# A change to a kernel

A Trainium2 kernel in Tile. Each change is traced through the code before it is run; then its result is given, and at the end why.

## The inputs

From the reference program:

~~~python
kernel_name = 'mk_flamingo_gated_d2_seqx_r4_c6ae40'
~~~

The reference program's inputs, by name, type and shape:

~~~text
x: float32 [16, 128, 512]
ctx_512: float32 [16, 128, 128]
g_xattn: float32 [2]
g_ffn: float32 [2]
L0_xattn_Wq: float32 [2048, 512]
L0_xattn_w_kc_q: float32 [16, 128, 384]
L0_xattn_w_kc_kv: float32 [16, 128, 128]
L0_xattn_W_qr: float32 [16, 384, 64]
L0_xattn_W_kr: float32 [16, 128, 64]
L0_xattn_Wo: float32 [512, 2048]
L0_ffn_Wr: float32 [512, 8]
L0_ffn_br: float32 [8]
L0_ffn_W1: float32 [512, 2048]
L0_ffn_b1: float32 [2048]
L0_ffn_W2: float32 [2048, 512]
L0_ffn_b2: float32 [512]
L0_ffn_A1: float32 [8, 16, 512]
L0_ffn_B1: float32 [8, 2048, 16]
L0_ffn_A2: float32 [8, 16, 2048]
L0_ffn_B2: float32 [8, 512, 16]
L1_xattn_Wq: float32 [512, 512]
L1_xattn_Wkv_expand: float32 [1024, 128]
L1_xattn_Wout: float32 [512, 512]
L1_ffn_U: float32 [8, 512, 64]
L1_ffn_V: float32 [8, 64, 512]
L1_ffn_W1: float32 [512, 512]
L1_ffn_b1: float32 [512]
L1_ffn_W2: float32 [512, 8]
L1_ffn_b2: float32 [8]
~~~

## The kernel

This version passes the check below. Parts that the changes do not touch are left out, as marked.

~~~python
from contextlib import ExitStack
import concourse.bass as bass
import concourse.tile as tile
from concourse import mybir
from concourse.bass import ts
from concourse.masks import make_causal_mask, make_identity
from concourse._compat import with_exitstack
F32 = mybir.dt.float32
AF = mybir.ActivationFunctionType
ALU = mybir.AluOpType
AX = mybir.AxisListType
PSUM = bass.MemoryType.PSUM
P = 128
NB = 16
D = 512
ND = D // P
GB = 4
NG = NB // GB
GT = GB * P
H = 16
NPAIR = H // 2
R = 64
QC = 3
FF = 2048
NF = FF // P
E = 8
ER = 16
# ... lines 28 to 33 stand in the diff
@with_exitstack
# ... lines 35 to 41 stand in the diff
    m_vT, m_uT, m_w1, m_b1, m_w2, m_b2,
    out,
):
    nc = tc.nc
    const = ctx.enter_context(tc.tile_pool(name="const", bufs=1))
    xp = ctx.enter_context(tc.tile_pool(name="xp", bufs=1))
    wp = ctx.enter_context(tc.tile_pool(name="wp", bufs=1))
    lnp = ctx.enter_context(tc.tile_pool(name="lnp", bufs=2))
    ps_mm = ctx.enter_context(tc.tile_pool(name="ps_mm", bufs=4, space=PSUM))
    ps_tr = ctx.enter_context(tc.tile_pool(name="ps_tr", bufs=2, space=PSUM))
    ps_acc = ctx.enter_context(tc.tile_pool(name="ps_acc", bufs=2, space=PSUM))
    def mm_tile(name):
        return ps_mm.tile([P, 512], F32, tag="mm", name=name)
    def tr_tile(name):
        return ps_tr.tile([P, 512], F32, tag="tr", name=name)
    def acc_tile(name):
        return ps_acc.tile([P, 512], F32, tag="acc", name=name)
    flip = [0]
    def evacuate(dst, src):
        flip[0] ^= 1
        if flip[0]:
            nc.vector.tensor_copy(dst, src)
        else:
            nc.scalar.copy(dst, src)
    ident = const.tile([P, P], F32, name="ident")
    make_identity(nc, ident)
    causal = const.tile([P, P], F32, name="causal")
    make_causal_mask(nc, causal, mask_val=MASKED)
    eps_t = const.tile([P, 1], F32, name="eps_t")
    nc.gpsimd.memset(eps_t, EPS)
    order = const.tile([P, E], F32, name="order")
    for e in range(E):
        nc.gpsimd.memset(order[:, e : e + 1], float(E - e))
    xt = []
    for b in range(NB):
        t = xp.tile([P, D], F32, tag=f"x{b}", name=f"x{b}")
        xt.append(t)
# ... lines 79 to 94 stand in the diff
        n = f"{layer}_{g}"
        xnT = lnp.tile([P, ND, GT], F32, tag="xnT", name=f"xnT_{n}", bufs=1)
        mv = lnp.tile([P, GB, 2], F32, tag="mv", name=f"mv_{n}")
        for i in range(GB):
            st = lnp.tile([P, 6], F32, tag="st", name=f"st_{n}_{i}")
            nc.vector.bn_stats(st, xt[g * GB + i])
            nc.vector.bn_aggr(mv[:, i, :], st)
        rstd = lnp.tile([P, GB], F32, tag="rstd", name=f"rstd_{n}")
        nc.scalar.activation(rstd, mv[:, :, 1], AF.Sqrt, bias=eps_t)
        nc.vector.reciprocal(rstd, rstd)
        for i in range(GB):
            xn = lnp.tile([P, D], F32, tag="xn", name=f"xn_{n}_{i}")
            nc.vector.tensor_scalar(
                xn, xt[g * GB + i], mv[:, i, 0:1], rstd[:, i : i + 1],
                ALU.subtract, ALU.mult,
            )
            tr = tr_tile(f"xtr_{n}_{i}")
            for c in range(ND):
# ... lines 113 to 118 stand in the diff
        nmx = small.tile([P, 4], F32, tag="nmx", name=f"nmx_{n}")
        nc.vector.tensor_reduce(
            nmx, src.rearrange("p (i l) -> p i l", l=P), AX.X, ALU.max, negate=True
        )
        den = small.tile([P, 4], F32, tag="den", name=f"den_{n}")
        for i in range(4):
            nc.scalar.activation(
                dst[:, ts(i, P)], src[:, ts(i, P)], AF.Exp,
                bias=nmx[:, i : i + 1], accum_out=den[:, i : i + 1],
            )
        rden = small.tile([P, 4], F32, tag="rden", name=f"rden_{n}")
        nc.vector.reciprocal(rden, den)
        d3 = dst.rearrange("p (i l) -> p i l", l=P)
        nc.gpsimd.tensor_tensor(
# ... lines 133 to 138 stand in the diff
                out=kv, in_=kvc[g * GB : (g + 1) * GB].rearrange("b l d -> l b d")
            )
            return kv
        def rope(g, kv):
            kvr = ap.tile([P, GB, P], F32, tag="kvr", name=f"kvr_{g}", bufs=1)
            rot = ap.tile([P, GB, P], F32, tag="e", name=f"rot_{g}", bufs=3)
            half = P // 2
            cos_b = cos_sb.unsqueeze(1).to_broadcast([P, GB, P])
            nc.gpsimd.tensor_tensor(kvr, kv, cos_b, ALU.mult)
            for lo, hi in ((0, half), (half, 0)):
                nc.gpsimd.tensor_tensor(
                    rot[:, :, lo : lo + half], kv[:, :, hi : hi + half],
                    sin_sb[:, lo : lo + half].unsqueeze(1).to_broadcast([P, GB, half]),
                    ALU.mult,
                )
            nc.gpsimd.tensor_tensor(
                kvr[:, :, :half], kvr[:, :, :half], rot[:, :, :half], ALU.subtract
            )
            nc.gpsimd.tensor_tensor(
                kvr[:, :, half:], kvr[:, :, half:], rot[:, :, half:], ALU.add
            )
            tr = tr_tile(f"kvtr_{g}")
            for i in range(GB):
                nc.tensor.transpose(tr[:, ts(i, P)], kvr[:, i, :], ident)
            kvT = ap.tile([P, GT], F32, tag="kv", name=f"kvT_{g}", bufs=1)
            evacuate(kvT, tr)
            return kvr, kvT
        def key(g, p, kvT):
            k_ps = mm_tile(f"k_ps{g}_{p}")
            nc.tensor.matmul(k_ps, wkr_sb[:, ts(p, P)], kvT, start=True, stop=True)
            k_p = ap.tile([P, GT], F32, tag=f"k{p}", name=f"k_{g}_{p}", bufs=1)
            evacuate(k_p, k_ps)
            return k_p
        def query(g, p, xnT):
            q_ps = mm_tile(f"q_ps{g}_{p}")
            for c in range(ND):
                nc.tensor.matmul(
                    q_ps, fq[:, c, ts(p, P)], xnT[:, c, :],
                    start=(c == 0), stop=(c == ND - 1),
                )
            q_p = ap.tile([P, GT], F32, tag=f"q{p}", name=f"q_{g}_{p}", bufs=1)
            evacuate(q_p, q_ps)
# ... lines 181 to 183 left out
        with tc.tile_pool(name="fold", bufs=3, side="right") as fp:
            kv_0 = load_kv(0)
            for b in range(GB):
                nc.scalar.dma_start(out=xt[b], in_=x[b])
            loaded = []
            def load_pair(p):
                wq_p = fp.tile([P, 2, D], F32, tag="wq", name=f"wq_{p}")
                wcq_p = fp.tile([P, 2, QC, P], F32, tag="wcq", name=f"wcq_{p}")
                wqr_p = fp.tile([P, 2, QC, R], F32, tag="wqr", name=f"wqr_{p}")
                hs = slice(2 * p, 2 * p + 2)
                nc.sync.dma_start(
                    out=wcq_p, in_=wcqT[hs].rearrange("h (p c) k -> p h c k", c=QC)
                )
                nc.sync.dma_start(
                    out=wqr_p, in_=wqr[hs].rearrange("h (p c) r -> p h c r", c=QC)
# ... lines 199 to 203 left out
                loaded.append((wq_p, wcq_p, wqr_p))
            load_pair(0)
            nc.scalar.dma_start(out=cos_sb, in_=cos_t)
            nc.scalar.dma_start(out=sin_sb, in_=sin_t)
            nc.scalar.dma_start(out=wkr_sb, in_=wkr)
            nc.scalar.dma_start(out=gates[:, 0:2], in_=g_x.partition_broadcast(P))
            nc.scalar.dma_start(out=gates[:, 2:4], in_=g_f.partition_broadcast(P))
            nc.scalar.activation(gates, gates, AF.Tanh)
            def fold_first(p):
                _, wcq_p, wqr_p = loaded[p]
                m_sb = fp.tile([P, 2, R], F32, tag="m", name=f"m_{p}")
                for j in range(2):
                    m_ps = mm_tile(f"m_ps{p}_{j}")
# ... lines 217 to 221 left out
                    nc.vector.tensor_copy(m_sb[:, j, :], m_ps[:, ts(j, R)])
                return m_sb
            def fold_second(p, m_sb):
                wq_p = loaded[p][0]
                for j in range(2):
                    f_ps = mm_tile(f"f_ps{p}_{j}")
                    for c in range(ND):
                        nc.tensor.matmul(
                            f_ps[:, ts(c, P)], wq_p[:, j, ts(c, P)], m_sb,
                            start=True, stop=True,
                        )
                    nc.scalar.copy(
                        fq[:, :, ts(2 * p + j, R)],
                        f_ps.rearrange("p (c r) -> p c r", r=P)[:, :, ts(j, R)],
# ... lines 236 to 238 left out
            m_next = fold_first(0)
            kvr_0, kvT_0 = rope(0, kv_0)
            for p in range(NPAIR):
                m_now = m_next
                if p + 3 < NPAIR:
                    load_pair(p + 3)
                if p + 1 < NPAIR:
                    m_next = fold_first(p + 1)
                fold_second(p, m_now)
                k_0.append(key(0, p, kvT_0))
                if p == 0:
                    xnT_0 = layernorm_T("a0", 0)
                q_0.append(query(0, p, xnT_0))
            for p in range(NPAIR):
                wckv_p = fp.tile([P, 2, P], F32, tag="wckv", name=f"wckv_{p}", bufs=4)
                nc.sync.dma_start(
                    out=wckv_p, in_=wckv[2 * p : 2 * p + 2].rearrange("h k d -> k h d")
                )
                wo_p = fp.tile([P, 2, D], F32, tag="wo", name=f"wo_{p}", bufs=4)
                nc.sync.dma_start(
                    out=wo_p,
                    in_=woT[2 * p * P : (2 * p + 2) * P, :].rearrange("(h p) d -> p h d", p=P),
                )
                for j in range(2):
                    o_ps = mm_tile(f"o_ps{p}_{j}")
                    nc.tensor.matmul(
                        o_ps, wckv_p[:, j, :], wo_p[:, j, :], start=True, stop=True
                    )
# ... lines 267 to 273 stand in the diff
        nc.sync.dma_start(out=a1_sb, in_=f_a1T.rearrange("(c p) r -> p c r", p=P))
        b1_sb = wf.tile([P, FF], F32, name="b1_sb")
        nc.sync.dma_start(out=b1_sb, in_=f_b1T)
        a2_sb = wf.tile([P, NF, E * ER], F32, name="a2_sb")
        nc.sync.dma_start(out=a2_sb, in_=f_a2T.rearrange("(c p) r -> p c r", p=P))
        b2_sb = wf.tile([P, D], F32, name="b2_sb")
        nc.sync.dma_start(out=b2_sb, in_=f_b2T)
# ... lines 281 to 288 stand in the diff
            if g == 0:
                kvr, k_r, q_r = kvr_0, k_0, q_0
            else:
                kvr, kvT = rope(g, load_kv(g))
                xnT = layernorm_T("a0", g)
                k_r, q_r = [], []
                for p in range(NPAIR):
                    k_r.append(key(g, p, kvT))
                    q_r.append(query(g, p, xnT))
            def attend(i, hf):
                scores = [mm_tile(f"s_ps{g}_{i}_{hf}_{j}") for j in range(2)]
                for n in range(4):
                    p = 4 * hf + n
                    for j in range(2):
                        rows = slice(j * R, (j + 1) * R)
                        nc.tensor.matmul(
                            scores[j][:, ts(n, P)],
                            q_r[p][rows, ts(i, P)], k_r[p][rows, ts(i, P)],
                            start=True, stop=True,
                        )
                es = []
                for j in range(2):
                    n = f"{g}_{i}_{hf}_{j}"
                    e = ap.tile([P, 4 * P], F32, tag="e", name=f"e_{n}", bufs=3)
                    exp_normalised(sp, scores[j], e, f"a0_{n}")
                    es.append(e)
                return es
            def gather(i, hf, es):
                cx = []
                for j in range(2):
                    n = f"{g}_{i}_{hf}_{j}"
                    tr = tr_tile(f"etr_{n}")
                    for m in range(4):
                        nc.tensor.transpose(tr[:, ts(m, P)], es[j][:, ts(m, P)], ident)
                    eT = ap.tile([P, 4 * P], F32, tag="eT", name=f"eT_{n}")
                    evacuate(eT, tr)
                    c_ps = acc_tile(f"c_ps{n}")
                    nc.tensor.matmul(c_ps, kvr[:, i, :], eT, start=True, stop=True)
                    c_sb = ap.tile(
                        [P, 4 * P], F32, tag=f"c{hf}{j}", name=f"c_{n}", bufs=1
                    )
                    evacuate(c_sb, c_ps)
                    cx.append(c_sb)
                return cx
            steps = [(i, hf) for i in range(GB) for hf in range(2)]
            ahead, cx = attend(*steps[0]), {}
            for s, (i, hf) in enumerate(steps):
                now = ahead
                if s + 1 < len(steps):
                    ahead = attend(*steps[s + 1])
                cx[hf] = gather(i, hf, now)
                if hf == 0:
                    continue
                o_ps = mm_tile(f"y_ps{g}_{i}")
                for h in range(H):
                    nc.tensor.matmul(
                        o_ps, cx[h // 8][h % 2][:, ts(h % 8 // 2, P)], fo[:, h, :],
                        start=(h == 0), stop=(h == H - 1),
                    )
                residual(g * GB + i, o_ps, gate_x[0])
    w2_sb = wp.tile([P, NF, D], F32, tag="w32a", name="w2_sb")
    for s in range(2):
        rows = slice(s * FF // 2, (s + 1) * FF // 2)
        nc.sync.dma_start(
            out=w2_sb[:, s * NF // 2 : (s + 1) * NF // 2, :],
            in_=f_w2[rows].rearrange("(c p) d -> p c d", p=P),
        )
    aqo_sb = wp.tile([P, 2 * ND, D], F32, tag="w16", name="aqo_sb")
    nc.sync.dma_start(out=aqo_sb[:, :ND, :], in_=a_wqT.rearrange("(c p) d -> p c d", p=P))
    nc.sync.dma_start(out=aqo_sb[:, ND:, :], in_=a_woT.rearrange("(c p) d -> p c d", p=P))
    akv_sb = wp.tile([P, 2 * D], F32, tag="w4", name="akv_sb")
    nc.sync.dma_start(out=akv_sb, in_=a_wkvT)
    with tc.tile_pool(name="f0", bufs=1) as fp, tc.tile_pool(name="f0t", bufs=4) as tp, \
            tc.tile_pool(name="f0s", bufs=1) as sp:
        for g in range(NG):
            xnT = layernorm_T("f0", g)
            r_ps = mm_tile(f"r_ps{g}")
            for i in range(GB):
                for c in range(ND):
                    nc.tensor.matmul(
                        r_ps[:, ts(i, E)], xnT[:, c, ts(i, P)], wr_sb[:, c, :],
                        start=(c == 0), stop=(c == ND - 1),
                    )
            def small(name, w=E):
                shape = [P, GB, w] if w > 1 else [P, GB]
                return sp.tile(shape, F32, tag=name, name=f"{name}_{g}")
            def per_token(v):
                return v.unsqueeze(2).to_broadcast([P, GB, E])
            pr = small("pr")
            nc.vector.tensor_tensor(
                pr, r_ps[:, : GB * E].rearrange("p (i e) -> p i e", e=E),
                br_sb.unsqueeze(1).to_broadcast([P, GB, E]), ALU.add,
# ... lines 381 to 383 left out
            nc.vector.tensor_tensor(pr, pr, per_token(top), ALU.subtract)
            nc.scalar.activation(pr, pr, AF.Exp)
            tot = small("tot", 1)
            nc.vector.tensor_reduce(tot, pr, AX.X, ALU.add)
            nc.vector.reciprocal(tot, tot)
            nc.vector.tensor_tensor(pr, pr, per_token(tot), ALU.mult)
            w_k, sel_k = [], []
            for k in range(2):
# ... lines 392 to 395 left out
                nc.vector.tensor_tensor(
                    sel, sel, order.unsqueeze(1).to_broadcast([P, GB, E]), ALU.mult
# ... lines 398 to 401 left out
                if k == 0:
                    nc.vector.scalar_tensor_tensor(pr, sel, -4.0, pr, ALU.mult, ALU.add)
                w_k.append(w)
                sel_k.append(sel)
            wsum = small("wsum", 1)
            nc.vector.tensor_tensor(wsum, w_k[0], w_k[1], ALU.add)
            selT, wT = [], []
            for k in range(2):
                for what, dst in (("sel", selT), ("w", wT)):
                    wide = tp.tile([P, GB * E, ER], F32, tag="t", name=f"{what}x_{g}_{k}")
                    if what == "sel":
                        src = sel_k[k].rearrange("p i e -> p (i e)")
                        nc.gpsimd.tensor_copy(
                            wide, src.unsqueeze(2).to_broadcast([P, GB * E, ER])
                        )
                    else:
                        nc.gpsimd.tensor_copy(
                            wide.rearrange("p (i e) r -> p i (e r)", e=E),
                            w_k[k].unsqueeze(2).to_broadcast([P, GB, P]),
                        )
                    wide = wide.rearrange("p (i e) r -> p i (e r)", e=E)
                    tr = tr_tile(f"{what}tr_{g}_{k}")
                    for i in range(GB):
                        nc.tensor.transpose(tr[:, ts(i, P)], wide[:, i, :], ident)
                    t = fp.tile([P, GT], F32, tag=f"{what}T{k}", name=f"{what}T_{g}_{k}")
                    evacuate(t, tr)
                    dst.append(t)
            t_ps = mm_tile(f"t_ps{g}")
            for c in range(ND):
                nc.tensor.matmul(
                    t_ps, a1_sb[:, c, :], xnT[:, c, :], start=(c == 0), stop=(c == ND - 1)
                )
            t1 = []
            for k in range(2):
                t = fp.tile([P, GT], F32, tag=f"t1_{k}", name=f"t1_{g}_{k}")
                nc.vector.scalar_tensor_tensor(
                    t, t_ps, LORA_SCALE, selT[k], ALU.mult, ALU.mult
                )
                t1.append(t)
            t2_ps = [acc_tile(f"t2_ps{g}_{k}") for k in range(2)]
            mix = []
            def up(f):
                h_ps = mm_tile(f"h_ps{g}_{f}")
                for c in range(ND):
                    nc.tensor.matmul(
                        h_ps, w1_sb[:, c, ts(f, P)], xnT[:, c, :],
                        start=(c == 0), stop=(c == ND - 1),
                    )
                base = tp.tile([P, GT], F32, tag="t", name=f"base_{g}_{f}")
                nc.scalar.activation(
                    base, h_ps, AF.Identity, bias=bias1_sb[:, f : f + 1]
                )
                act = []
                for k in range(2):
                    l_ps = mm_tile(f"l_ps{g}_{f}_{k}")
                    nc.tensor.matmul(
                        l_ps, b1_sb[:, ts(f, P)], t1[k], start=True, stop=True
                    )
                    a = tp.tile([P, GT], F32, tag="t", name=f"a_{g}_{f}_{k}")
                    nc.vector.tensor_tensor(a, l_ps, base, ALU.add)
                    nc.scalar.activation(a, a, AF.Gelu_apprx_tanh)
                    nc.vector.tensor_tensor(a, a, wT[k], ALU.mult)
                    act.append(a)
                m = fp.tile([P, GT], F32, tag=f"mix{f}", name=f"mix_{g}_{f}")
                nc.gpsimd.tensor_tensor(m, act[0], act[1], ALU.add)
                mix.append(m)
                return act
            def adapt(f, act):
                for k in range(2):
                    nc.tensor.matmul(
                        t2_ps[k], a2_sb[:, f, :], act[k],
                        start=(f == 0), stop=(f == NF - 1),
                    )
            for f in range(NF):
                adapt(f, up(f))
            t2 = []
            for k in range(2):
                t = tp.tile([P, GT], F32, tag="t", name=f"t2_{g}_{k}")
                nc.vector.scalar_tensor_tensor(
                    t, t2_ps[k], LORA_SCALE, selT[k], ALU.mult, ALU.mult
                )
                t2.append(t)
            nc.gpsimd.tensor_tensor(t2[0], t2[0], t2[1], ALU.add)
            for i in range(GB):
                y_ps = mm_tile(f"fy_ps{g}_{i}")
                for f in range(NF):
                    nc.tensor.matmul(
                        y_ps, mix[f][:, ts(i, P)], w2_sb[:, f, :],
                        start=(f == 0), stop=False,
                    )
                nc.tensor.matmul(
                    y_ps, t2[0][:, ts(i, P)], b2_sb, start=False, stop=True
                )
                y = tp.tile([P, D], F32, tag="t", name=f"fy_{g}_{i}")
                nc.vector.scalar_tensor_tensor(
# ... lines 497 to 659 stand in the diff
        np.float32(10000.0), np.arange(0, P, 2, dtype=np.float32) / np.float32(P)
    )
    freqs = np.arange(P, dtype=np.float32)[:, None] * inv.astype(np.float32)[None, :]
    sin = np.repeat(np.sin(freqs), 2, axis=-1).astype(np.float32)
    cos = np.repeat(np.cos(freqs), 2, axis=-1).astype(np.float32)
    return sin, cos
def kernel(**inputs):
    import numpy as np
    import concourse.bacc as bacc
    from concourse.bass_utils import run_bass_kernel_spmd as run
    a = {k: np.asarray(v) for k, v in inputs.items()}
    sin, cos = _rope_tables()
# ... lines 672 to 677 stand in the diff
        "wcqT": a["L0_xattn_w_kc_q"].transpose(0, 2, 1),
        "wqr": a["L0_xattn_W_qr"],
        "wckv": a["L0_xattn_w_kc_kv"],
        "woT": a["L0_xattn_Wo"].T,
        "wkr": a["L0_xattn_W_kr"].transpose(1, 0, 2).reshape(P, H * R),
        "sin_t": sin,
        "cos_t": cos,
        "f_wr": a["L0_ffn_Wr"],
        "f_br": a["L0_ffn_br"],
        "f_w1": a["L0_ffn_W1"],
        "f_b1": a["L0_ffn_b1"],
        "f_w2": a["L0_ffn_W2"],
        "f_b2": a["L0_ffn_b2"],
        "f_a1T": a["L0_ffn_A1"].reshape(E * ER, D).T,
        "f_b1T": a["L0_ffn_B1"].transpose(0, 2, 1).reshape(E * ER, FF),
        "f_a2T": a["L0_ffn_A2"].reshape(E * ER, FF).T,
        "f_b2T": a["L0_ffn_B2"].transpose(0, 2, 1).reshape(E * ER, D),
        "a_wqT": a["L1_xattn_Wq"].T,
        "a_wkvT": a["L1_xattn_Wkv_expand"].T,
        "a_woT": a["L1_xattn_Wout"].T,
        "m_vT": a["L1_ffn_V"].reshape(K2 * R2, D).T,
        "m_uT": a["L1_ffn_U"].transpose(0, 2, 1).reshape(K2 * R2, D),
        "m_w1": a["L1_ffn_W1"],
        "m_b1": a["L1_ffn_b1"],
        "m_w2": a["L1_ffn_W2"],
        "m_b2": a["L1_ffn_b2"],
    }
    nc = bacc.Bacc("TRN2", target_bir_lowering=False, num_devices=1)
    sent, aps = {}, []
    for name, v in arrays.items():
        v = np.ascontiguousarray(v)
        sent[f"in_{name}"] = v
        aps.append(
            nc.dram_tensor(
# ... lines 712 to 714 left out
    aps.append(nc.dram_tensor("out_0", (NB, P, D), F32, kind="ExternalOutput").ap())
# ... lines 716 to 719 left out
~~~

## The check

Each version is built for the chip and then run in the instruction-level simulator with its race detector on. The run must end, and the outputs must be finite and agree with the reference within bounds. A version can fail by a data race, a semaphore race, a deadlock, NaN or inf, wrong values, a read of memory that it has not written, or a refusal by the build. The simulator fills memory that was never written with NaN and refuses most reads of bytes that still belong to an earlier tile. Tile gives a tile its slot at its first write; tiles of one tag take their slots in the order in which the code first writes them, while other ready work may be reordered; a deadlock over slots is found when the kernel is built. The race detector takes semaphore waits and drains, with what follows from them, as order. Queue order serves between TensorE's matmuls and transposes, except in the row-tile case below; on another engine it does not order a compute instruction's write after an earlier compute instruction's read, whatever the distance. It also counts as data races, when nothing orders them, two engines on one PSUM bank and 32-partition quadrant, reads included; two matmuls from different row tiles of one tiling mode into one bank and quadrant; and two Pool instructions in which different Q7 cores both read or both write the same 16 partitions, the cores being counted from each operand's start partition. A wait on an engine's compute instruction covers its earlier compute instructions. Most reads of SBUF or PSUM bytes last written under another tensor's name are refused, padding included.

## Change 1, to the kernel above

~~~diff
--- before.py
+++ after.py
@@ -28,6 +28,9 @@
 LORA_SCALE = 2.0
 HD = 32
 K2 = 8
+BK = 32
+NK = P // BK
+AHEAD = 2
 R2 = 64
 EPS = 1e-5
 MASKED = -3.4028234663852886e38
@@ -35,7 +38,7 @@
 def kernel_body(
     ctx: ExitStack,
     tc: tile.TileContext,
-    x, kvc, g_x, g_f,
+    x, kvc, kvcT, g_x, g_f,
     wq, wcqT, wqr, wckv, woT, wkr, sin_t, cos_t,
     f_wr, f_br, f_w1, f_b1, f_w2, f_b2, f_a1T, f_b1T, f_a2T, f_b2T,
     a_wqT, a_wkvT, a_woT,
@@ -79,16 +82,14 @@
     gates = const.tile([P, 4], F32, name="gates")
     gate_x = [gates[:, i : i + 1] for i in range(2)]
     gate_f = [gates[:, 2 + i : 3 + i] for i in range(2)]
-    cos_sb = const.tile([P, P], F32, name="cos_sb")
-    sin_sb = const.tile([P, P], F32, name="sin_sb")
     wkr_sb = wp.tile([P, H * R], F32, tag="w4", name="wkr_sb")
     fq = wp.tile([P, ND, H * R], F32, tag="w16", name="fq")
     fo = wp.tile([P, H, D], F32, tag="w32a", name="fo")
     wr_sb = const.tile([P, ND, E], F32, name="wr_sb")
     br_sb = const.tile([P, E], F32, name="br_sb")
     bias1_sb = const.tile([P, NF], F32, name="bias1_sb")
-    bias2_sb = const.tile([P, D], F32, name="bias2_sb")
-    mw2_sb = const.tile([P, ND, K2], F32, name="mw2_sb")
+    mw2_sb = const.tile([P, ND, BK], F32, name="mw2_sb")
+    nc.gpsimd.memset(mw2_sb, 0.0)
     mb1_sb = const.tile([P, ND], F32, name="mb1_sb")
     mb2_sb = const.tile([P, K2], F32, name="mb2_sb")
     def layernorm_T(layer, g):
@@ -113,6 +114,10 @@
                 nc.tensor.transpose(tr[:, ts(c, P)], xn[:, ts(c, P)], ident)
             evacuate(xnT[:, :, ts(i, P)], tr.rearrange("p (c t) -> p c t", t=P))
         return xnT
+    def matmul(*args, **kw):
+        tc.keep_in_program_order(nc.tensor.matmul(*args, **kw))
+    def transpose(*args):
+        tc.keep_in_program_order(nc.tensor.transpose(*args))
     def residual(b, ps, gate):
         nc.vector.scalar_tensor_tensor(xt[b], ps, gate, xt[b], ALU.mult, ALU.add)
     def exp_normalised(small, src, dst, n):
@@ -133,6 +138,8 @@
             d3, d3, rden.unsqueeze(2).to_broadcast([P, 4, P]), ALU.mult
         )
     with tc.tile_pool(name="a0", bufs=2) as ap, tc.tile_pool(name="a0s", bufs=3) as sp:
+        cos_sb = ap.tile([P, P], F32, name="cos_sb", bufs=1)
+        sin_sb = ap.tile([P, P], F32, name="sin_sb", bufs=1)
         def load_kv(g):
             kv = ap.tile([P, GB, P], F32, tag="kv", name=f"kv_{g}", bufs=1)
             nc.sync.dma_start(
@@ -267,7 +274,8 @@
                     evacuate(fo[:, 2 * p + j, :], o_ps)
         for b in range(GB, NB):
             nc.scalar.dma_start(out=xt[b], in_=x[b])
-        wf = ctx.enter_context(tc.tile_pool(name="wf", bufs=1, side="right"))
+        wf_pool = tc.tile_pool(name="wf", bufs=1, side="right")
+        wf = wf_pool.__enter__()
         w1_sb = wf.tile([P, ND, FF], F32, tag="w1_sb", name="w1_sb")
         nc.sync.dma_start(out=w1_sb, in_=f_w1.rearrange("(c p) f -> p c f", p=P))
         a1_sb = wf.tile([P, ND, E * ER], F32, name="a1_sb")
@@ -281,8 +289,9 @@
         nc.sync.dma_start(out=wr_sb, in_=f_wr.rearrange("(c p) e -> p c e", p=P))
         nc.sync.dma_start(out=br_sb, in_=f_br.partition_broadcast(P))
         nc.sync.dma_start(out=bias1_sb, in_=f_b1.rearrange("(c p) -> p c", p=P))
+        bias2_sb = wf.tile([P, D], F32, name="bias2_sb")
         nc.sync.dma_start(out=bias2_sb, in_=f_b2.partition_broadcast(P))
-        nc.sync.dma_start(out=mw2_sb, in_=m_w2.rearrange("(c p) e -> p c e", p=P))
+        nc.sync.dma_start(out=mw2_sb[:, :, :K2], in_=m_w2.rearrange("(c p) e -> p c e", p=P))
         nc.sync.dma_start(out=mb1_sb, in_=m_b1.rearrange("(c p) -> p c", p=P))
         nc.sync.dma_start(out=mb2_sb, in_=m_b2.partition_broadcast(P))
         for g in range(NG):
@@ -497,163 +506,282 @@
                     y, bias2_sb, wsum[:, i : i + 1], y_ps, ALU.mult, ALU.add
                 )
                 residual(g * GB + i, y, gate_f[0])
-    mw_sb = wf.tile([P, 3 * ND, D], F32, tag="w1_sb", name="mw_sb")
+    wf_pool.__exit__(None, None, None)
+    wm = ctx.enter_context(tc.tile_pool(name="wm", bufs=1, side="right"))
+    mw_sb = wm.tile([P, 3 * ND, D], F32, name="mw_sb")
     for i, w in enumerate((m_w1, m_vT, m_uT)):
         nc.sync.dma_start(
             out=mw_sb[:, i * ND : (i + 1) * ND, :], in_=w.rearrange("(c p) d -> p c d", p=P)
         )
-    with tc.tile_pool(name="a1", bufs=2) as ap, tc.tile_pool(name="a1s", bufs=3) as sp:
+    scratch = wp.tile([P, 4, H, P], F32, tag="w32a", name="scratch")
+    nc.gpsimd.memset(scratch[:, : AHEAD + 1], 0.0)
+    with tc.tile_pool(name="l1", bufs=2) as ap, tc.tile_pool(name="l1s", bufs=3) as sp, \
+            tc.tile_pool(name="l1d", bufs=2, space=bass.MemoryType.DRAM) as dp:
         scale = 1.0 / float(HD) ** 0.5
         causal_b = causal.unsqueeze(1).to_broadcast([P, 4, P])
-        for g in range(NG):
-            kv = ap.tile([P, GB, P], F32, tag="kv", name=f"kv1_{g}", bufs=1)
+        other = ap.tile([P, H, P], F32, tag="eb", name="other_blocks", bufs=1)
+        tokens = {}
+        def moments(layer, g):
+            mv = tokens.get((layer, g))
+            if mv is None:
+                mv = sp.tile([P, GB, 2], F32, tag=f"mv_{layer}", name=f"mv_{layer}_{g}")
+                tokens[layer, g] = mv
+                if layer == "a1":
+                    for i in range(GB):
+                        moment(layer, g, i)
+            return mv
+        def moment(layer, g, i):
+            st = lnp.tile([P, 6], F32, tag="st", name=f"st_{layer}_{g}_{i}")
+            nc.vector.bn_stats(st, xt[g * GB + i])
+            nc.vector.bn_aggr(moments(layer, g)[:, i, :], st)
+        def deviations(layer, g, mv):
+            rstd = sp.tile([P, GB], F32, tag=f"rstd_{layer}", name=f"rstd_{layer}_{g}")
+            nc.scalar.activation(rstd, mv[:, :, 1], AF.Sqrt, bias=eps_t)
+            nc.vector.reciprocal(rstd, rstd)
+            return rstd
+        def normal(layer, g, i, mv, rstd):
+            xn = lnp.tile([P, D], F32, tag="xn", name=f"xn_{layer}_{g}_{i}")
+            nc.vector.tensor_scalar(
+                xn, xt[g * GB + i], mv[:, i, 0:1], rstd[:, i : i + 1],
+                ALU.subtract, ALU.mult,
+            )
+            return xn
+        def layernorm_T_by_blocks(layer, g):
+            n = f"{layer}_{g}"
+            xb = ap.tile([P, ND, GB, P], F32, tag="xb", name=f"xb_{n}", bufs=1)
+            pool = ap if layer == "a1" else lnp
+            xnT = pool.tile([P, ND, GT], F32, tag="xnT", name=f"xnT_{n}", bufs=1)
+            mv = moments(layer, g)
+            rstd = deviations(layer, g, mv)
+            for i in range(GB):
+                xn = normal(layer, g, i, mv, rstd)
+                nc.vector.transpose(xb[:, :, i, :], xn.rearrange("p (c w) -> p c w", c=ND))
+            src = xb.rearrange("p c b (j t) -> p (c b) j t", t=BK)
+            dst = xnT.rearrange("p c (b t) -> p (c b) t", t=P)
+            for i in range(NK):
+                for j in range(NK):
+                    nc.sync.dma_start(
+                        out=dst[ts(j, BK), :, ts(i, BK)], in_=src[ts(i, BK), :, j, :]
+                    )
+            return xnT
+        kvT, xa, ks, qs = {}, {}, {}, {}
+        def prepare(g):
+            kvT[g] = ap.tile([P, GT], F32, tag="kvT", name=f"kv1T_{g}")
             nc.sync.dma_start(
-                out=kv, in_=kvc[g * GB : (g + 1) * GB].rearrange("b l d -> l b d")
-            )
-            tr = tr_tile(f"kv1tr_{g}")
-            for i in range(GB):
-                nc.tensor.transpose(tr[:, ts(i, P)], kv[:, i, :], ident)
-            kvT = ap.tile([P, GT], F32, tag="kvT", name=f"kv1T_{g}", bufs=1)
-            evacuate(kvT, tr)
-            ks = []
-            for c in range(ND):
-                k_ps = mm_tile(f"k1_ps{g}_{c}")
-                nc.tensor.matmul(k_ps, akv_sb[:, ts(c, P)], kvT, start=True, stop=True)
-                k_c = ap.tile([P, GT], F32, tag=f"k{c}", name=f"k1_{g}_{c}", bufs=1)
-                evacuate(k_c, k_ps)
-                ks.append(k_c)
-            xnT = layernorm_T("a1", g)
-            qs = []
-            for c in range(ND):
-                q_ps = mm_tile(f"q1_ps{g}_{c}")
-                for d in range(ND):
-                    nc.tensor.matmul(
-                        q_ps, aqo_sb[:, d, ts(c, P)], xnT[:, d, :],
-                        start=(d == 0), stop=(d == ND - 1),
-                    )
-                q_c = ap.tile([P, GT], F32, tag=f"q{c}", name=f"q1_{g}_{c}", bufs=1)
-                evacuate(q_c, q_ps)
-                qs.append(q_c)
-            def attend(i):
-                v_ps = acc_tile(f"v1_ps{g}_{i}")
-                nc.tensor.matmul(v_ps, kvT[:, ts(i, P)], akv_sb[:, D:], start=True, stop=True)
-                v = ap.tile([P, D], F32, tag="v", name=f"v1_{g}_{i}")
-                evacuate(v, v_ps)
-                scores = [mm_tile(f"s1_ps{g}_{i}_{j}") for j in range(4)]
-                for jp in range(2):
-                    for c in range(ND):
-                        for j in (2 * jp, 2 * jp + 1):
-                            rows = slice(j * HD, (j + 1) * HD)
-                            nc.tensor.matmul(
-                                scores[j][:, ts(c, P)],
-                                qs[c][rows, ts(i, P)], ks[c][rows, ts(i, P)],
-                                start=True, stop=True,
-                            )
-                es = []
-                for j in range(4):
-                    n = f"{g}_{i}_{j}"
-                    e = ap.tile([P, 4 * P], F32, tag="e", name=f"e1_{n}", bufs=8)
-                    nc.vector.scalar_tensor_tensor(
-                        e.rearrange("p (c l) -> p c l", l=P),
-                        scores[j].rearrange("p (c l) -> p c l", l=P),
-                        scale, causal_b, ALU.mult, ALU.add,
-                    )
-                    exp_normalised(sp, e, e, f"a1_{n}")
-                    es.append(e)
-                return v, es
-            def project(i, v, es):
-                eTs = []
-                for j in range(4):
-                    n = f"{g}_{i}_{j}"
-                    tr = tr_tile(f"e1tr_{n}")
-                    for c in range(ND):
-                        nc.tensor.transpose(tr[:, ts(c, P)], es[j][:, ts(c, P)], ident)
-                    eT = ap.tile([P, 4 * P], F32, tag=f"eT{j}", name=f"e1T_{n}", bufs=1)
-                    evacuate(eT, tr)
-                    eTs.append(eT)
-                o_ps = acc_tile(f"o1_ps{g}_{i}")
+                out=kvT[g].rearrange("d (b l) -> d b l", l=P),
+                in_=kvcT[:, g * GB : (g + 1) * GB, :],
+            )
+            xa[g] = layernorm_T_by_blocks("a1", g)
+            ks[g], qs[g] = [], []
+        def keys(g, c):
+            k_ps = tr_tile(f"k1_ps{g}_{c}")
+            matmul(k_ps, akv_sb[:, ts(c, P)], kvT[g], start=True, stop=True)
+            k_c = ap.tile([P, GT], F32, tag=f"k{c}", name=f"k1_{g}_{c}", bufs=1)
+            evacuate(k_c, k_ps)
+            ks[g].append(k_c)
+        def queries(g, c):
+            q_ps = tr_tile(f"q1_ps{g}_{c}")
+            for d in range(ND):
+                matmul(
+                    q_ps, aqo_sb[:, d, ts(c, P)], xa[g][:, d, :],
+                    start=(d == 0), stop=(d == ND - 1),
+                )
+            q_c = ap.tile([P, GT], F32, tag=f"q{c}", name=f"q1_{g}_{c}")
+            evacuate(q_c, q_ps)
+            qs[g].append(q_c)
+        vs, eTs, oTs = {}, {}, {}
+        def score(b):
+            g, i = divmod(b, GB)
+            v_ps = tr_tile(f"v1_ps{b}")
+            matmul(
+                v_ps, kvT[g][:, ts(i, P)], akv_sb[:, D:], start=True, stop=True
+            )
+            vs[b] = ap.tile([P, D], F32, tag="v", name=f"v1_{b}", bufs=AHEAD + 1)
+            nc.scalar.copy(vs[b], v_ps)
+            scores = [mm_tile(f"s1_ps{b}_{j}") for j in range(4)]
+            for jp in range(2):
                 for c in range(ND):
-                    for j in range(4):
-                        h = 4 * c + j
-                        nc.tensor.matmul(
-                            o_ps[j * HD : (j + 1) * HD, ts(c, P)],
-                            v[:, ts(h, HD)], eTs[j][:, ts(c, P)],
+                    for j in (2 * jp, 2 * jp + 1):
+                        rows = slice(j * HD, (j + 1) * HD)
+                        matmul(
+                            scores[j][:, ts(c, P)],
+                            qs[g][c][rows, ts(i, P)], ks[g][c][rows, ts(i, P)],
                             start=True, stop=True,
                         )
-                oT = ap.tile([P, 4 * P], F32, tag="oT", name=f"o1T_{g}_{i}", bufs=1)
-                evacuate(oT, o_ps)
-                y_ps = acc_tile(f"y1_ps{g}_{i}")
-                for c in range(ND):
-                    nc.tensor.matmul(
-                        y_ps, oT[:, ts(c, P)], aqo_sb[:, ND + c, :],
-                        start=(c == 0), stop=(c == ND - 1),
-                    )
-                residual(g * GB + i, y_ps, gate_x[1])
-            ahead = attend(0)
-            for i in range(GB):
-                now, ahead = ahead, attend(i + 1) if i + 1 < GB else None
-                project(i, *now)
-    with tc.tile_pool(name="f1", bufs=2) as fp, tc.tile_pool(name="f1s", bufs=2) as sp:
-        for g in range(NG):
-            xnT = layernorm_T("f1", g)
-            hs = []
-            for c in range(ND):
-                h_ps = mm_tile(f"h1_ps{g}_{c}")
-                for d in range(ND):
-                    nc.tensor.matmul(
-                        h_ps, mw_sb[:, d, ts(c, P)], xnT[:, d, :],
-                        start=(d == 0), stop=(d == ND - 1),
-                    )
-                h_c = fp.tile([P, GT], F32, tag=f"h{c}", name=f"h1_{g}_{c}", bufs=1)
-                nc.scalar.activation(h_c, h_ps, AF.Relu, bias=mb1_sb[:, c : c + 1])
-                hs.append(h_c)
-            l_ps = acc_tile(f"l1_ps{g}")
+            eb = scratch[:, AHEAD + 1] if b % 2 else other
+            eT = eTs[b] = scratch[:, b % (AHEAD + 1)]
+            for j in range(4):
+                e = ap.tile([P, 4 * P], F32, tag="e", name=f"e1_{b}_{j}", bufs=4)
+                nc.vector.scalar_tensor_tensor(
+                    e.rearrange("p (c l) -> p c l", l=P),
+                    scores[j].rearrange("p (c l) -> p c l", l=P),
+                    scale, causal_b, ALU.mult, ALU.add,
+                )
+                exp_normalised(sp, e, e, f"a1_{b}_{j}")
+                nc.vector.transpose(
+                    eb[:, 4 * j : 4 * j + 4, :], e.rearrange("p (c l) -> p c l", l=P)
+                )
+            for q in range(NK):
+                for k in range(q + 1):
+                    nc.sync.dma_start(
+                        out=eT[ts(k, BK), :, ts(q, BK)], in_=eb[ts(q, BK), :, ts(k, BK)]
+                    )
+        def values(b):
+            o_ps = acc_tile(f"o1_ps{b}")
+            for c in range(ND):
+                for j in range(4):
+                    h = 4 * c + j
+                    matmul(
+                        o_ps[j * HD : (j + 1) * HD, ts(c, P)],
+                        vs[b][:, ts(h, HD)], eTs[b][:, 4 * j + c, :],
+                        start=True, stop=True,
+                    )
+            oTs[b] = ap.tile([P, 4 * P], F32, tag="oT", name=f"o1T_{b}", bufs=1)
+            nc.scalar.copy(oTs[b], o_ps)
+        def project(b):
+            y_ps = acc_tile(f"y1_ps{b}")
+            for c in range(ND):
+                matmul(
+                    y_ps, oTs[b][:, ts(c, P)], aqo_sb[:, ND + c, :],
+                    start=(c == 0), stop=(c == ND - 1),
+                )
+            residual(b, y_ps, gate_x[1])
+            moment("f1", b // GB, b % GB)
+        xf, hs, share, avT = {}, {}, {}, {}
+        ready = {"projected": 0, "ranked": GB}
+        def advance(what, n):
+            ready[what] += n
+            g = len(xf)
+            if g < NG and ready["projected"] >= GB * (g + 1) and ready["ranked"] >= GB * (g + 1):
+                hs[g], avT[g] = [], []
+                if g < NG - 1:
+                    xf[g] = layernorm_T_by_blocks("f1", g)
+                else:
+                    mv = moments("f1", g)
+                    last.extend((mv, deviations("f1", g, mv)))
+                    xf[g] = lnp.tile([P, ND, GT], F32, tag="xnT", name=f"xnT_f1_{g}", bufs=1)
+        last = []
+        def normalise_last(i):
+            g = NG - 1
+            xn = normal("f1", g, i, *last)
+            tr = tr_tile(f"xtr_f1_{g}_{i}")
+            for c in range(ND):
+                transpose(tr[:, ts(c, P)], xn[:, ts(c, P)], ident)
+            evacuate(xf[g][:, :, ts(i, P)], tr.rearrange("p (c t) -> p c t", t=P))
+        def hidden(g, c):
+            h_ps = tr_tile(f"h1_ps{g}_{c}")
+            for d in range(ND):
+                matmul(
+                    h_ps, mw_sb[:, d, ts(c, P)], xf[g][:, d, :],
+                    start=(d == 0), stop=(d == ND - 1),
+                )
+            h_c = ap.tile([P, GT], F32, tag=f"h{c}", name=f"h1_{g}_{c}", bufs=1)
+            nc.scalar.activation(h_c, h_ps, AF.Relu, bias=mb1_sb[:, c : c + 1])
+            hs[g].append(h_c)
+        def shares(g):
+            l_ps = tr_tile(f"l1_ps{g}")
             for i in range(GB):
                 for c in range(ND):
-                    nc.tensor.matmul(
-                        l_ps[:, ts(i, K2)], hs[c][:, ts(i, P)], mw2_sb[:, c, :],
+                    matmul(
+                        l_ps[ts(i, BK), :P], mw2_sb[:, c, :], hs[g][c][:, ts(i, P)],
                         start=(c == 0), stop=(c == ND - 1),
                     )
-            al = sp.tile([P, GB, K2], F32, tag="al", name=f"al_{g}")
+            lt = sp.tile([P, NK, BK], F32, tag="lt", name=f"lt_{g}", bufs=1)
+            nc.vector.transpose(lt.rearrange("p n k -> p (n k)"), l_ps[:, :P])
+            al = lt[:, :, :K2]
             nc.vector.tensor_tensor(
-                al, l_ps[:, : GB * K2].rearrange("p (i k) -> p i k", k=K2),
-                mb2_sb.unsqueeze(1).to_broadcast([P, GB, K2]), ALU.add,
-            )
-            red = sp.tile([P, GB], F32, tag="red", name=f"red_{g}")
-            red_b = red.unsqueeze(2).to_broadcast([P, GB, K2])
+                al, al, mb2_sb.unsqueeze(1).to_broadcast([P, NK, K2]), ALU.add
+            )
+            red = sp.tile([P, NK], F32, tag="red", name=f"red_{g}")
+            red_b = red.unsqueeze(2).to_broadcast([P, NK, K2])
             nc.vector.tensor_reduce(red, al, AX.X, ALU.max)
             nc.vector.tensor_tensor(al, al, red_b, ALU.subtract)
             nc.scalar.activation(al, al, AF.Exp)
             nc.vector.tensor_reduce(red, al, AX.X, ALU.add)
             nc.vector.reciprocal(red, red)
             nc.vector.tensor_tensor(al, al, red_b, ALU.mult)
+            ls = sp.tile([P, P], F32, tag="ls", name=f"ls_{g}", bufs=1)
+            nc.vector.transpose(ls, lt.rearrange("p n k -> p (n k)"))
+            held = dp.tile([K2, GT], F32, tag="held", name=f"held_{g}")
             for i in range(GB):
-                b = g * GB + i
-                v_ps = mm_tile(f"vx_ps{b}")
-                for d in range(ND):
-                    nc.tensor.matmul(
-                        v_ps, xnT[:, d, ts(i, P)], mw_sb[:, ND + d, :],
-                        start=(d == 0), stop=(d == ND - 1),
-                    )
-                av = fp.tile([P, D], F32, tag="av", name=f"av_{b}")
-                nc.vector.tensor_tensor(
-                    av.rearrange("p (k r) -> p k r", r=R2),
-                    v_ps.rearrange("p (k r) -> p k r", r=R2),
-                    al[:, i, :].unsqueeze(2).to_broadcast([P, K2, R2]), ALU.mult,
-                )
-                tr = tr_tile(f"avtr_{b}")
+                nc.sync.dma_start(out=held[:, ts(i, P)], in_=ls[i * BK : i * BK + K2, :])
+            share[g] = ap.tile([P, ND, GT], F32, tag="share", name=f"share_{g}", bufs=1)
+            pairs = held.rearrange("(c j) t -> j c t", j=2)
+            for j in range(2):
+                nc.sync.dma_start(
+                    out=share[g][ts(j, R2)], in_=pairs[j].partition_broadcast(R2)
+                )
+        def ranks(g, c):
+            v_ps = tr_tile(f"vx_ps{g}_{c}")
+            for d in range(ND):
+                matmul(
+                    v_ps, mw_sb[:, ND + d, ts(c, P)], xf[g][:, d, :],
+                    start=(d == 0), stop=(d == ND - 1),
+                )
+            a = share[g][:, c, :]
+            nc.vector.tensor_tensor(a, v_ps, a, ALU.mult)
+            avT[g].append(a)
+            advance("ranked", 1)
+        def mixture(g, i):
+            y_ps = acc_tile(f"my_ps{g}_{i}")
+            for c in range(ND):
+                matmul(
+                    y_ps, avT[g][c][:, ts(i, P)], mw_sb[:, 2 * ND + c, :],
+                    start=(c == 0), stop=(c == ND - 1),
+                )
+            b = g * GB + i
+            residual(b, y_ps, gate_f[1])
+            nc.sync.dma_start(out=out[b], in_=xt[b])
+            if g == NG - 2:
+                normalise_last(i)
+        def prepare_units(g):
+            yield 0, lambda: prepare(g)
+            for c in range(ND):
+                yield 4, lambda c=c: queries(g, c)
+        def ffn_units(g):
+            for c in range(ND):
+                yield 4, lambda c=c: hidden(g, c)
+            yield 1, lambda: shares(g)
+            for c in range(ND):
+                yield 4, lambda c=c: ranks(g, c)
+            for i in range(GB):
+                yield 4, lambda i=i: mixture(g, i)
+        fill = []
+        for g in range(1, NG):
+            fill += [(GB * g - GB - 1, n, u) for n, u in prepare_units(g)]
+            if g >= 2:
+                f = g - 2
+                fill += [(GB * f + GB + AHEAD, n, u) for n, u in ffn_units(f)]
+        units = list(ffn_units(NG - 2))
+        fill += [(NB + AHEAD - 4, n, u) for n, u in units[:-GB]]
+        fill += [(NB + AHEAD, n, u) for n, u in units[-GB:]]
+        def take(step, matmuls):
+            while fill and matmuls > 0 and fill[0][0] <= step:
+                _, n, unit = fill.pop(0)
+                unit()
+                matmuls -= n
+        for _, unit in prepare_units(0):
+            unit()
+        for c in range(ND):
+            keys(0, c)
+        for s in range(NB + AHEAD):
+            b = s - AHEAD
+            if s < NB:
+                score(s)
+            if s < NB - 1 and s % GB == GB - 1:
                 for c in range(ND):
-                    nc.tensor.transpose(tr[:, ts(c, P)], av[:, ts(c, P)], ident)
-                avT = fp.tile([P, D], F32, tag="avT", name=f"avT_{b}")
-                evacuate(avT, tr)
-                y_ps = acc_tile(f"my_ps{b}")
-                for c in range(ND):
-                    nc.tensor.matmul(
-                        y_ps, avT[:, ts(c, P)], mw_sb[:, 2 * ND + c, :],
-                        start=(c == 0), stop=(c == ND - 1),
-                    )
-                residual(b, y_ps, gate_f[1])
-                nc.sync.dma_start(out=out[b], in_=xt[b])
+                    keys(s // GB + 1, c)
+            take(s, 4)
+            if b >= 0:
+                values(b)
+            take(s, 4)
+            if b >= 0:
+                project(b)
+                advance("projected", 1)
+            take(s, 5)
+        take(NB + AHEAD, 1000)
+        for _, unit in ffn_units(NG - 1):
+            unit()
 def _rope_tables():
     import numpy as np
     inv = np.float32(1.0) / np.power(
@@ -672,6 +800,7 @@
     arrays = {
         "x": a["x"],
         "kvc": a["ctx_512"],
+        "kvcT": a["ctx_512"].transpose(2, 0, 1),
         "g_x": a["g_xattn"],
         "g_f": a["g_ffn"],
         "wq": a["L0_xattn_Wq"],
~~~

### Trace

1. The hunks in order.
 - Constants BK=32, NK=4, AHEAD=2.
 - New input `kvcT`, second in the signature and in `arrays`.
 - `cos_sb`, `sin_sb` move to pool `a0`; `bias2_sb` moves to `wf`; `mw2_sb` grows to [P,4,32] with a memset.
 - `matmul` and `transpose` wrappers keep program order.
 - `wf` is closed by hand and `wm` opened on the right.
 - Layer 1 is rewritten: `scratch` (tag w32a), pools `l1`, `l1s`, `l1d` (DRAM), block transposes plus DMAs, a queue `fill`, PSUM tags mm, tr, acc.

2. Space in layer 1, in bytes.
 - const: 512+512+32+32+32+128+32+64+512+32+32 = 1920.
 - xp 32768; wp 4096+16384+32768 = 53248; lnp 8192+4096+192 = 12480. Subtotal 100416; wm 24576 gives 124992.
 - l1 in KiB: eb 8, xb 8, xnT 8, kvT 4, k 8, q 16, v 6, e 8, oT 2, h 8, share 8 = 84, so 86016, giving 211008.
 - l1s: eight 32-byte tags times 3 = 768, plus lt and ls 1024 = 1792.
 - Total 212800. The Trainium skill's SBUF page gives 224 less 16 KiB, about 208 KiB = 212992. It just fits.

3. Space in a0 beside wf. wf is 32+2+8+8+2+2 = 54 KiB = 55296. a0 is kv 2, kvr 2, e 6, k 16, q 16, eT 4, c 8, cos/sin 1 = 55 KiB = 56320. a0s is 288. With 100416 that is 212320, also under. Fold needs 47 KiB on the right, less than 54.

4. Pool order. `wf_pool.__exit__` comes after the f0 pools close, and nothing else is open on the right side. `w1_sb`, `bias2_sb` and the rest have their last readers in f0; `mw_sb` is first written after that. Closed.

5. Does the block transpose give xnT? `xb[32i+r,c,b,32j+t]` holds xn[32i+t, 128c+32j+r]. The DMA puts `src[ts(i),:,j,:]` at `dst[ts(j),:,ts(i)]`, so feature 32j+r meets token 32i+t. All 16 (i,j) pairs run, so xnT is fully written. (c b) merges at stride 128. Partitions come from dim 0 alone.

6. Attention. `eb[32q+r, h, 32k+t]` is e[32q+t, 32k+r]; the DMA places it at `eT[32k+r, h, 32q+t]`, key by query. Only k ≤ q is copied. Are the other blocks stale? `nc.gpsimd.memset(scratch[:, : AHEAD + 1], 0.0)` covers slots 0..2, no copy ever touches k > q there, and those probabilities are zero under the causal mask. Slot 3 has no memset, but the four transposes of each odd score write all 16 heads before the copy. `other` likewise. The index 4j+c agrees in writer and reader.

7. Slot reuse. score(0) writes eT slot 0, values(0) reads it at s=2, score(3) rewrites it at s=3. score(15) writes slot 0, values(15) reads at s=17. `vs` has 3 buffers: at s=2 v2 takes the third, and v3 follows values(0). Tile tracks these accesses, so the rewrite waits.

8. Does `fill` deliver in time?
 - Step 0: the takes of 4, 4, 5 run prepare(1)+q0, q1, q2+q3. The queries are needed at s=4.
 - Step 3: keys(1) come first, then prepare(2) and its queries; kvT[2] takes kvT[0]'s buffer after score(3).
 - Step 5: project(3) makes projected 4 against ranked 4, so xf[0] is made. Step 6 runs the four hidden. Step 7 runs shares and four ranks (ranked 8). Step 8 runs the mixtures.
 - Step 9: project(7) makes projected 8 and xf[1]; then prepare(3) with queries, before keys(3) at s=11.
 - Steps 10 to 12: FFN 1, ranked 12. Step 13: xf[2]. Steps 14 and 15: hidden, shares, ranks, ranked 16.
 - Step 17: project(15) gives projected 16, so `last` and xf[3] are set. `take(18,1000)` runs mixture(2,i), each with `normalise_last(i)`; FFN 3 follows.
 No list is indexed before it is filled.

9. Could single buffers close a cycle? xnT in lnp for xf[1] follows ranks(0); xf[3] follows ranks(2). share[g+1] follows mixture(g), h[g+1] follows shares(g), oT is read by project(b) before values(b+1). Every last reader precedes the next first write in code, and each tr and acc tile is drained before two more of its tag. TensorE program order agrees with that order. The inner working of `keep_in_program_order` is not printed.

10. Shares. Four M=32 outputs fall in quadrants 0..3 of one bank, K=128 each. The skill's PSUM page confines a `first_mm` clear to the written quadrants, so the sums are independent. Padding columns of `mw2_sb` are zero: Pool's memset precedes the DMA into `[:, :, :K2]` on the same tile. The transpose gives lt[32i+r, n, k] for token 32n+r; columns 8..31 are written zeros. The second transpose returns expert rows 32i..32i+7. `held` gets all four column blocks. `pairs[j]` is [4,512], experts 2c+j, broadcast to partitions 64j..64j+63, matching feature 128c+64j+r. The product in place then serves as lhsT against U chunk c.

11. PSUM pairs. Score row tiles j=0..3 use four separate mm banks, and reuse waits on the VectorE read. o_ps column tiles share a bank in distinct quadrants under one full row tile. VectorE takes at most one PSUM tensor in each new instruction. No Pool instruction or DMA touches PSUM.

12. Statistics. moment("f1") reads xt after residual(b). The mixture residual changes xt only after that group's xn has been read. For group 3, mixture(2) changes tokens 8..11 while normalise_last reads 12..15. a1 moments read groups not yet changed by layer 1. The output store follows the final residual.

13. `kvcT` has shape (128,16,128) and slices to [128,4,128], matching the view of kvT. Signature and dict order agree.

14. Forecast: nothing found breaks order, values or coverage. The riskiest new access is the partly filled eT, closed by the memset of slots 0..2; the tightest place is SBUF, closed at 212800 of about 208 KiB. What remains is whether the builder accepts the three-dimensional VectorE transposes, on which the Trainium skill does not say anything contrary. A pass is expected.

Verdict before the run: it passes the check (chance of passing: 80 in 100).

### Result

The version passed the check.

## Why change 1 passed

A near version deadlocked:

~~~text
DeadlockException: Deadlock detected!
Tile kv1T_2_5896 (needed by I-5897, InstDMACopy from kernel.py::570) is waiting for a slot of tag 'kvT' of pool 'l1' (bufs=2); all of that tag's slots are held by kv1T_0_5556, kv1T_1_5734.
Tile q1_2_0_5949 (needed by I-5950, InstTensorCopy from kernel.py::66) is waiting for a slot of tag 'q0' of pool 'l1' (bufs=2); all of that tag's slots are held by q1_0_0_5609, q1_1_0_5787.
Tile q1_ps2_2_5958 (needed by I-5959, InstMatmult from kernel.py::118) is waiting for a slot of tag 'tr' of pool 'ps_tr' (bufs=2); all of that tag's slots are held by q1_ps2_0_5944, q1_ps2_1_5951.
[cut]
~~~

From that version to this one:

~~~diff
--- before.py
+++ after.py
@@ -749,5 +749,5 @@
         fill = []
         for g in range(1, NG):
-            fill += [(-1, n, u) for n, u in prepare_units(g)]
+            fill += [(GB * g - GB - 1, n, u) for n, u in prepare_units(g)]
             if g >= 2:
                 f = g - 2
~~~

The riskiest place is where `take` may run `prepare(2)`. Tags `kvT` and `q{c}` have two slots, and group 0's are read until `score(3)`. The line that keeps this right is `fill += [(GB * g - GB - 1, n, u) for n, u in prepare_units(g)]`: its gates are -1, 3 and 7, so group g starts only once group g-2's last score stands earlier in code.

In the near version every gate is -1. Step 0 consumes `prepare(1)` and its four queries. Step 1, after `score(1)`, takes `prepare(2)` with queries 0 and 1, then queries 2 and 3. The message agrees: `kv1T_2` waits on `kv1T_0` and `kv1T_1`, and `q1_2_0` on `q1_0_0` and `q1_1_0`. `q1_ps2_2` waits for a `tr` slot held by `q1_ps2_0` and `q1_ps2_1`.

Group 0's slots need `score(2)` and `score(3)`, whose matmuls stand behind these queries under `keep_in_program_order`, and whose `v_ps` also needs `tr`. That closing edge is likely, since the message is cut there.

The rule comes from the code and message: with slots full and TensorE order pinned, the old tile's last reader on TensorE must come before the TensorE work that waits, directly or through another slot such as `tr`, for the new tile. In the passing version it does.

The trace in hindsight. Step 8 decided it: it places `prepare(2)` at step 3 and says `kvT[2]` "takes kvT[0]'s buffer after score(3)". Steps 7 and 9 support it for the other buffers, though none names the `q{c}` slots.

One detail of step 8 is false: at step 9 "project(7) makes projected 8 and xf[1]; then prepare(3) with queries". `take(9, 4)` runs `prepare(3)` and query 0 first, and query 1 also precedes `project(7)`; only queries 2 and 3 follow. The conclusion stands. Step 1 also miscounts: it calls `kvcT` "second in the signature and in `arrays`", but it stands third in both, after `x` and `kvc`. The two orders still agree, as step 13 says.

The space totals recount to 212800 and 212320 bytes. Step 9 rested on the unprinted `keep_in_program_order`, and step 14 left open whether the builder takes the three-dimensional VectorE transposes. The pass settles both for build and simulator; a chip run is not run.

To carry over. When prefetch work is queued between pipeline steps with TensorE order pinned, work out at which step each unit runs, and check that the last reader of the slot it reuses already stands earlier in code.
